# Rebalancing the causal mask, the key and query splits and the row-maximum negation across the PE, Vector, Scalar and GpSimd engines

A Trainium2 kernel in raw Bass, reviewed for correctness before it was run.

## The reference

~~~python
import numpy as np
import jax
import jax.numpy as jnp
def _softmax(x, axis=-1):
    return jax.nn.softmax(x, axis=axis)
def _gelu(x):
    return jax.nn.gelu(x, approximate=True)
def _silu(x):
    return jax.nn.silu(x)
def _sigmoid(x):
    return jax.nn.sigmoid(x)
def _layernorm(x, axis=-1, eps=1e-05):
    m = jnp.mean(x, axis=axis, keepdims=True)
    v = jnp.var(x, axis=axis, keepdims=True)
    return (x - m) / jnp.sqrt(v + eps)
def _scatter_add(tgt, idx, src, axis=0):
    return tgt.at[idx].add(src)
def _segment_sum(src, seg, n):
    return jax.ops.segment_sum(src, seg, n)
kernel_name = 'mk_macaron_d1_jaxref_r8_602ba0'
def setup_inputs(seed: int=0):
    np.random.seed(seed)
    _w = jnp.asarray
    def _L0_attn_setup():
        import jax, jax.numpy as jnp
        import numpy as np
        N_EMBD = 128
        N_HEAD = 16
        HEAD_DIM = N_EMBD // N_HEAD
        LATENT_DIM = N_EMBD // 2
        B, T = (4, 256)
        key = jax.random.key(seed)
        ks = jax.random.split(key, 5)
        def init(k, fan_in, fan_out):
            bound = 1.0 / np.sqrt(fan_in)
            return jax.random.uniform(k, (fan_in, fan_out), jnp.float32, -bound, bound)
        return {'x': jax.random.normal(ks[0], (B, T, N_EMBD), jnp.float32), 'Wc_down': init(ks[1], N_EMBD, LATENT_DIM), 'Wq_up': init(ks[2], LATENT_DIM, N_EMBD), 'Wkv_up': init(ks[3], LATENT_DIM, 2 * HEAD_DIM), 'Wc_proj': init(ks[4], N_EMBD, N_EMBD)}
    _L0_attn_in = _L0_attn_setup()
    def _L0_ffn_setup():
        import jax, jax.numpy as jnp
        import numpy as np
        B, N, D = (4, 256, 128)
        SPARSITY = 0.01
        key = jax.random.key(seed)
        k1, k2, k3 = jax.random.split(key, 3)
        x = jax.random.normal(k1, (B, N, D), dtype=jnp.float32)
        spatial = jax.random.normal(k2, (D, D), dtype=jnp.float32) * 0.02
        freq = jnp.fft.fft(spatial, axis=-1)
        k = int(D * SPARSITY)
        mag = jnp.abs(freq)
        kth = jax.lax.top_k(mag, k)[0][:, -1:]
        w_sparse = jnp.where(mag >= kth, freq, 0.0 + 0j)
        bias = jax.random.normal(k3, (D,), dtype=jnp.float32) * 0.01
        return {'x': x, 'w_freq_real': jnp.real(w_sparse).astype(jnp.float32), 'w_freq_imag': jnp.imag(w_sparse).astype(jnp.float32), 'bias': bias}
    _L0_ffn_in = _L0_ffn_setup()
    _d = {'L0_attn_x': _L0_attn_in['x'], 'L0_attn_Wc_down': _L0_attn_in['Wc_down'], 'L0_attn_Wq_up': _L0_attn_in['Wq_up'], 'L0_attn_Wkv_up': _L0_attn_in['Wkv_up'], 'L0_attn_Wc_proj': _L0_attn_in['Wc_proj'], 'L0_ffn_w_freq_real': _L0_ffn_in['w_freq_real'], 'L0_ffn_w_freq_imag': _L0_ffn_in['w_freq_imag'], 'L0_ffn_bias': _L0_ffn_in['bias']}
    _x0 = _d['L0_attn_x']
    _d['L0_attn_x'] = jax.random.normal(jax.random.fold_in(jax.random.key(seed), 1), (4, 1024, 128), dtype=_x0.dtype)
    del _x0
    return _d
def reference(L0_attn_x, L0_attn_Wc_down, L0_attn_Wq_up, L0_attn_Wkv_up, L0_attn_Wc_proj, L0_ffn_w_freq_real, L0_ffn_w_freq_imag, L0_ffn_bias):
    def _L0_attn_ref(x, Wc_down, Wq_up, Wkv_up, Wc_proj):
        import jax, jax.numpy as jnp
        import numpy as np
        N_EMBD = 128
        N_HEAD = 16
        HEAD_DIM = N_EMBD // N_HEAD
        LATENT_DIM = N_EMBD // 2
        B, T = (4, 256)
        Bsz, Tlen, C = x.shape
        latent = x @ Wc_down
        q = (latent @ Wq_up).reshape(Bsz, Tlen, N_HEAD, HEAD_DIM)
        kv = latent @ Wkv_up
        k, v = (kv[..., :HEAD_DIM], kv[..., HEAD_DIM:])
        scale = 1.0 / np.sqrt(HEAD_DIM)
        att = jnp.einsum('bthd,bsd->bhts', q, k) * scale
        causal = jnp.tril(jnp.ones((Tlen, Tlen), dtype=bool))
        att = jnp.where(causal[None, None], att, -jnp.inf)
        att = jax.nn.softmax(att, axis=-1)
        y = jnp.einsum('bhts,bsd->bthd', att, v).reshape(Bsz, Tlen, C)
        return y @ Wc_proj
    def _L0_ffn_ref(x, w_freq_real, w_freq_imag, bias):
        import jax, jax.numpy as jnp
        import numpy as np
        B, N, D = (4, 256, 128)
        SPARSITY = 0.01
        w = jax.lax.complex(w_freq_real, w_freq_imag)
        x_freq = jnp.fft.fft(x, axis=-1)
        y_freq = jnp.einsum('bnd,do->bno', x_freq, w)
        y = jnp.real(jnp.fft.ifft(y_freq, axis=-1))
        return y + bias
    x = L0_attn_x
    x = x + 0.5 * _L0_ffn_ref(_layernorm(x, axis=-1), L0_ffn_w_freq_real, L0_ffn_w_freq_imag, L0_ffn_bias)
    x = x + _L0_attn_ref(_layernorm(x, axis=-1), L0_attn_Wc_down, L0_attn_Wq_up, L0_attn_Wkv_up, L0_attn_Wc_proj)
    x = x + 0.5 * _L0_ffn_ref(_layernorm(x, axis=-1), L0_ffn_w_freq_real, L0_ffn_w_freq_imag, L0_ffn_bias)
    return x
_drawn_inputs = setup_inputs
def setup_inputs(seed=0):
    import zlib
    import numpy as np
    out = dict(_drawn_inputs(seed))
    spreads = {}
    factors = {'L0_attn_Wc_down': 4.031,
     'L0_attn_Wq_up': 8.0,
     'L0_attn_Wkv_up': 3.8,
     'L0_attn_Wc_proj': 3.942,
     'L0_ffn_bias': 6.128}
    for name, (base, spread) in spreads.items():
        noise = np.random.default_rng([zlib.crc32(name.encode()), seed]).standard_normal(out[name].shape)
        drawn = base * np.exp(spread * noise) if base else spread * noise
        out[name] = jnp.asarray(drawn.astype(out[name].dtype))
    for name, factor in factors.items():
        out[name] = (out[name] * factor).astype(out[name].dtype)
    return out
~~~

## The kernel before

This version passed the check below.

Parts that the change does not touch are left out, as marked.

~~~python
import itertools
from contextlib import ExitStack
import numpy as np
import concourse.bass as bass
from concourse import mybir
B, T, D = 4, 1024, 128
HEADS, HD, LATENT = 16, 8, 64
P = 128
BLK = 512
BLOCKS = B * T // BLK
TILES = BLK // P
GH = 4
GROUPS = HEADS // GH
UNITS = B * GROUPS
PARTS = 3
ROWS = PARTS * PARTS * HD
ROWS_MAX = ROWS + PARTS
ROWS_ALL = 96
NT = T // P
PROBS = 4
SLOTS = 4
LEAD = 18
LOAD_SPAN, LOAD_AHEAD = 4.2, 5.0
HALVED = (0, UNITS - 1)
FAST = {("ln1a", 0), ("ln1a", 1), ("ln2a", 0), ("ln3a", BLOCKS - 1)}
EPS = 1e-5
RSQRT_BITS = float(0x5F3759DF)
SCALE = 1.0 / float(np.sqrt(HD))
HIDE = -1e38
C_ID, C_COS, C_SIN, C_NSIN, C_CAUSAL, C_ALL = 0, 128, 256, 384, 512, 640
def constants():
    c = np.zeros((P, C_ALL), np.float64)
    j = np.arange(P)
    turn = 2 * np.pi * (np.outer(j, j) % P) / P
    c[:, C_ID:C_ID + P] = np.eye(P)
    c[:, C_COS:C_COS + P] = np.cos(turn)
    c[:, C_SIN:C_SIN + P] = np.sin(turn)
    c[:, C_NSIN:C_NSIN + P] = -np.sin(turn)
    c[:, C_CAUSAL:C_CAUSAL + P] = np.where(j[:, None] > j[None, :], HIDE, 0.0)
    return c.astype(np.float32)
def sweep1_tiles():
    out = []
    for tb in range(NT):
        keys = P * (tb + 1)
        for lo in range(0, keys, 512):
            width = min(512, keys - lo)
            heads = min(512 // width, GH // 2 if tb == 0 else GH)
            out += [(tb, lo, width, h, heads, lo + width == keys) for h in range(0, GH, heads)]
    return out
# ... lines 50 to 67 left out
CHUNKS, GROUP = s2_groups()
# ... lines 69 to 74 left out
ST = s2_tiles()
ST_UPTO = [sum(t[0] <= s for t in ST) for s in range(len(GROUP))]
LAST_ST = {(u, c): max(n for n, t in enumerate(ST) if GROUP[t[0]][1:3] == (u, c)) + 1
           for u in range(UNITS) for c in range(2)}
def max_count(u, part):
    before = sum(2 if v in HALVED else 1 for v in range(u % SLOTS, u, SLOTS))
    return 16 * (before + (part + 1 if u in HALVED else 1))
SECOND = {("zT", 1), ("ffn", 1), ("kv", 0), ("kT", 0)}
PRO_STEPS = ["ln1a", "ln1b", "zT", "ffn", "ln2a", "ln2b", "z2T", "q", "kv", "kT"]
EPI_STEPS = ["yT", "proj", "ln3a", "ln3b", "z3T", "ffn3"]
PE_STEP = {"zT": .87, "ffn": .87, "z2T": .87, "q": .87, "kv": .45, "kT": .23, "proj": .87, "z3T": .87, "ffn3": .87, "mT": .06}
DVE_STEP = {"ln1a": 2.0, "ffn": .75, "ln2a": 2.0, "q": 1.25, "kv": 1.0, "proj": .75,
            "ln3a": 2.0, "ffn3": .8, "mT": .3, "sel": .75, "yT": 1.9, "max": .25}
ACT_STEP = {"ln1b": 1.1, "ln2b": 1.1, "ln3b": 1.1, "zT": .62, "z2T": .62, "z3T": .62, "q": .62, "kv": .5, "kT": .75}
POOL_STEP = {"max": 1.5, "ln1a": 5.4, "ln2a": 4.1, "ln3a": 5.4, "q": 1.2}
HAND = .2
WARM_STEP, WARM_FILL = .24, 4
LOAD_STEP, STORE_STEP, MAX_STEP = 6.0, 7.0, 2.5
def start_items():
    out = [("do", "ln1a", 0), ("do", "ln1b", 0), ("do", "ln1a", 1)]
    out += [("job", "zT", 0), ("post", "zT", 0), ("do", "ln1b", 1), ("fill", 10), ("job", "ffn", 0), ("job", "zT", 1), ("post", "zT", 1)]
    out += [("fill", 6), ("job", "ffn", 1), ("post", "ffn", 0), ("do", "ln2a", 0), ("do", "ln2b", 0)]
    out += [("fill", 24), ("job", "z2T", 0), ("post", "z2T", 0), ("post", "ffn", 1), ("do", "ln2a", 1)]
    out += [("fill", 8), ("job", "q", 0), ("post", "q", 0), ("job", "kv", 0), ("post", "kv", 0), ("fill", 20)]
    out += [("job", "kT", 0), ("post", "kT", 0), ("do", "ln2b", 1), ("job", "z2T", 1), ("post", "z2T", 1)]
    return out
class Plan:
# ... lines 102 to 120 left out
    def at(self, when, what):
        self.events.append((when, next(self.order), what))
    def on_dve(self, ready, took):
        self.dve = max(self.dve, ready) + took
        return self.dve
    def on_act(self, ready, took):
        self.act = max(self.act, ready) + took
        return self.act
    def on_pool(self, ready, took):
        self.pool = max(self.pool, ready) + took
        return self.pool
    def chain(self, steps, j, finish, when):
# ... lines 133 to 145 left out
                self.chain(rest, j, finish, done)
            self.at(when, do)
            return
        def after(done):
            if name == "q":
                stored = self.on_pool(done, POOL_STEP["q"])
                self.at(stored, lambda: self.store(j))
            if name == "kv":
                self.v_at[j] = done
            if name == "kT":
                self.k_at[j] = done
            self.chain(rest, j, finish, done)
        self.job(when, 1, name, j, 0, after)
    def job(self, when, rank, name, key, m, after):
        self.at(when, lambda: self.jobs.append((rank, next(self.order), name, key, m, after)))
    def run_job(self, entry):
        self.jobs.remove(entry)
        rank, _, name, key, m, after = entry
        self.items.append(("job", name, key))
# ... lines 165 to 188 left out
    def load_half(self, u, c):
# ... lines 190 to 196 left out
        else:
            self.items.append(("sp", "load_q", u, c))
            self.load_end = max(self.load_end + LOAD_SPAN, self.pe + LOAD_STEP)
            self.q_at[u, c] = self.load_end
    def maxima(self, u, part):
        self.items.append(("max", u, part))
        done = self.on_pool(self.on_dve(self.dve, DVE_STEP["max"]) + .1, POOL_STEP["max"]) + .1
        def after(done):
            self.items.append(("sp", "max", u, part))
            for c in range(2) if part == 2 else (part,):
# ... lines 207 to 216 left out
        if (u, int(late)) not in self.q_at or 2 * b + late not in self.k_at:
            return None
        free = self.red_end[n - 3] + .1 if n >= 3 else 0.0
        return max(free, self.q_at[u, int(late)], self.k_at[2 * b + late])
    def run_s1(self):
        n = self.n_s1
        u, t = S1_ORDER[n]
        tb, lo, width, h0, heads, diagonal = S1[t]
        self.items.append(("s1", n, u, t))
        self.pe += heads * (width / 2400 + .005 + (.058 if diagonal else 0))
        self.red_end.append(self.on_dve(self.pe + HAND, .09 + heads * width / 960))
        self.n_s1 += 1
        if u in HALVED and t == N1_HALF - 1:
            self.maxima(u, 0)
        if t == N1 - 1:
            self.maxima(u, 1 if u in HALVED else 2)
    def st_ready(self):
        n = self.n_st
        if n >= len(ST):
            return None
# ... lines 237 to 349 left out
def macaron_program(nc, x, w_down, w_q, w_kv, w_proj, w_real, w_imag, bias, consts, out):
    f32, bf16 = mybir.dt.float32, mybir.dt.bfloat16
    i32 = mybir.dt.int32
    ALU, ACT, AX = mybir.AluOpType, mybir.ActivationFunctionType, mybir.AxisListType
    x_blk = x.rearrange("b (h n p) c -> (b h) p n c", n=TILES, p=P)
    out_blk = out.rearrange("b (h n p) c -> (b h) p n c", n=TILES, p=P)
    q_dram = nc.dram_tensor("q_parts_dram", [B, 2, GROUPS, PARTS, HD * GH, BLK], bf16, kind="Internal").ap()
# ... lines 357 to 359 left out
    with ctx:
        def sb(name, shape, dt=f32):
            return ctx.enter_context(nc.sbuf_tensor(name, shape, dt))
        def bank(name):
            return ctx.enter_context(nc.psum_tensor(name, [P, 512], f32))
        def sem(name):
            return ctx.enter_context(nc.semaphore(name))
        const = sb("const", [P, C_ALL])
        ident, cos, sin, nsin, causal = (
            const[:, c:c + P] for c in (C_ID, C_COS, C_SIN, C_NSIN, C_CAUSAL))
        ident16 = sb("ident16", [P, P], bf16)
        ones16 = sb("ones16", [P, P], bf16)
        causal16 = sb("causal16", [P, P], bf16)
        wr, wi = sb("wr", [P, D]), sb("wi", [P, D])
        wd, wq, wkv = sb("wd", [P, LATENT]), sb("wq", [LATENT, D]), sb("wkv", [LATENT, 2 * HD])
        wp = sb("wp", [P, D])
        bias_half = sb("bias_half", [P, D])
        bias_in = sb("bias_in", [P, D])
        ab = sb("ab", [P, 2 * D])
        m_half = sb("m_half", [P, D])
        wdT = sb("wdT", [LATENT, P])
        w_dq, w_dkv = sb("w_dq", [P, D]), sb("w_dkv", [P, 2 * HD])
        q_sb = sb("q_sb", [ROWS_MAX, SLOTS, 2, GH, BLK], bf16)
# ... lines 383 to 385 left out
        probs = sb("probs", [P, PROBS, GH, 512])
        def twice(name, shape, dt=f32):
            return [sb(f"{name}{m}", shape, dt) for m in range(2)]
        o_sb, mT = twice("o_sb", [P, 512]), twice("mT", [PARTS * GH * NT, P], bf16)
        rec = sb("rec", [P, GROUPS, NT * 2])
        y_sb = sb("y_sb", [P, NT * 2, 32])
        o_turned = twice("o_turned", [P, GROUPS, NT * 2, 32])
        mx = sb("mx", [P, 2, 2, GH, NT // 2])
        mx_pair = sb("mx_pair", [P, 2, 2, GH, NT // 2])
        m_rest = sb("m_rest", [P, 2, GH, NT // 2])
        m_parts = sb("m_parts", [P, PARTS, 2, GH, NT // 2], bf16)
        m_rest_half = sb("m_rest_half", [P, 1, GH, NT // 2])
        m_parts_half = sb("m_parts_half", [P, PARTS, 1, GH, NT // 2], bf16)
        xb, z1, z2 = (twice(n, [P, TILES, D]) for n in ("xb", "z1", "z2"))
        z1T, z2T = twice("z1T", [P, BLK]), twice("z2T", [P, BLK])
        q_parts, q_rest = twice("q_parts", [P, PARTS, BLK], bf16), twice("q_rest", [P, BLK])
        k_cols = twice("k_cols", [P, TILES, PARTS, PARTS, HD], bf16)
        k_rest = twice("k_rest", [P, TILES, HD])
        x2b, z3, out_sb = (sb(n, [P, TILES, D]) for n in ("x2b", "z3", "out_sb"))
        yT, z3T = sb("yT", [P, BLK]), sb("z3T", [P, BLK])
        stats, mv, rstd, var_eps, guess_bits, newton, shift = {}, {}, {}, {}, {}, {}, {}
        for n in (1, 2, 3):
            for m in range(2):
                stats[n, m], mv[n, m] = sb(f"stats{n}{m}", [P, TILES, 6]), sb(f"mv{n}{m}", [P, TILES, 2])
                rstd[n, m], var_eps[n, m] = sb(f"rstd{n}{m}", [P, TILES]), sb(f"var_eps{n}{m}", [P, TILES])
                guess_bits[n, m] = sb(f"guess_bits{n}{m}", [P, TILES], i32)
                shift[n, m] = sb(f"shift{n}{m}", [P, TILES])
# ... lines 413 to 421 left out
        q_loaded = [[sem(f"q_loaded{n}_{c}") for c in range(2)] for n in range(SLOTS)]
        max_loaded = [sem(f"max_loaded{n}") for n in range(SLOTS)]
        q_direct, q_stored, out_stored = sem("q_direct"), sem("q_stored"), sem("out_stored")
        masks_ready, ones_ready, bias_ready = sem("masks_ready"), sem("ones_ready"), sem("bias_ready")
        z_ready, mv_ready, rstd_ready = ({n: sem(f"{name}{n}") for n in (1, 2, 3)}
                                         for name in ("z_ready", "mv_ready", "rstd_ready"))
        xb_ready, x2_ready, x2b_ready = sem("xb_ready"), sem("x2_ready"), sem("x2b_ready")
        q1_ready, q2_ready, q_ready = sem("q1_ready"), sem("q2_ready"), sem("q_ready")
        q2_first, q1_first = sem("q2_first"), sem("q1_first")
        kc_ready, k_ready, v_ready = sem("kc_ready"), sem("k_ready"), sem("v_ready")
        misc_free = [sem(f"misc_free{m}") for m in range(2)]
        misc_act = [sem(f"misc_act{m}") for m in range(2)]
        misc_dve = [sem(f"misc_dve{m}") for m in range(2)]
        s1_ready, s1_free = sem("s1_ready"), sem("s1_free")
        st_ready, exp_done = sem("st_ready"), sem("exp_done")
        pv_done, o_taken, o_seen, yT_ready = sem("pv_done"), sem("o_taken"), sem("o_seen"), sem("yT_ready")
        mx_ready, m_ready, mT_ready, out_ready = sem("mx_ready"), sem("m_ready"), sem("mT_ready"), sem("out_ready")
        chain, pool_chain, fill_ready = sem("chain"), sem("pool_chain"), sem("fill_ready")
        block = ctx.enter_context(nc.Block())
# ... lines 441 to 452 left out
        def _(sp):
# ... lines 454 to 457 left out
            def store_q(j):
                sp.wait_ge(q_ready, seen(q_ready))
                for a in range(PARTS):
                    sp.dma_start(
                        q_dram[j // 2, j % 2, :, a, :, :], q_parts[side("q", j)][:, a, :]).then_inc(q_stored, 16)
                stored[0] += 16 * PARTS
            def load_half(u, c):
                src = q_dram[u // GROUPS, c, u % GROUPS]
                sp.dma_start(q_sb[0:ROWS, u % SLOTS, c, :, :].rearrange("p h t -> p (h t)"),
                             src.rearrange("a (d h) t -> (a d) (h t)", h=GH).unsqueeze(0)
                             .broadcast_to([PARTS, PARTS * HD, GH * BLK])).then_inc(q_loaded[u % SLOTS][c], 16)
            def load_q(u, c):
                sp.wait_ge(q_stored, 16 * PARTS * (2 * (u // GROUPS) + c + 1))
                if u >= SLOTS:
                    sp.wait_ge(exp_done, LAST_ST[u - SLOTS, c])
                load_half(u, c)
            def max_rows(u, part, turn):
                sp.wait_ge(mT_ready, seen(mT_ready))
                slot = u % SLOTS
# ... lines 477 to 479 left out
                else:
                    sp.dma_start(q_sb[ROWS:ROWS_MAX, slot, part, :, :].rearrange("a h t -> a (h t)"),
                                 mT[turn][0:PARTS * GH * NT // 2, :]).then_inc(max_loaded[slot], 16)
            def store_out(j):
                sp.wait_ge(out_ready, seen(out_ready))
                sp.dma_start(out_blk[j], out_sb[:, :, :]).then_inc(out_stored, 16)
            load_x(0)
            sp.dma_start(const[:, :], consts).then_inc(w_loaded, 16)
            sp.dma_start(wd[:, :], w_down).then_inc(w_loaded, 16)
            load_x(1)
            sp.dma_start(wkv[:, :], w_kv).then_inc(w_loaded, 16)
            for h in range(GH):
                sp.dma_start(wp[32 * h:32 * h + 32, :],
                             w_proj.rearrange("(g h d) c -> h g d c", g=GROUPS, h=GH)[h]).then_inc(wp_loaded, 16)
            for j in range(2, BLOCKS):
                load_x(j)
# ... lines 496 to 517 left out
        def _(pe):
# ... lines 519 to 550 left out
            def free(m):
                if in_use[m]:
                    pe.wait_ge(misc_free[m], seen(misc_free[m]))
                in_use[m] = False
            def job(name, key):
# ... lines 556 to 566 left out
                elif name == "proj":
                    pe.wait_ge(wp_loaded, 16 * GH)
                    pe.wait_ge(yT_ready, seen(yT_ready))
                    by_tile(yT, wp[:, :], D, at, misc_dve)
# ... lines 571 to 575 left out
                elif name == "kT":
                    if key == 0:
                        pe.wait_ge(masks_ready, 1)
                    pe.wait_ge(kc_ready, seen(kc_ready))
                    for n in range(TILES):
                        last = nc.tensor.transpose(
# ... lines 582 to 591 left out
            def sweep1(n, u, t):
# ... lines 593 to 595 left out
                if t == 0:
                    if u == 0:
                        pe.wait_ge(q_direct, 16 * PARTS * PARTS)
                    else:
                        pe.wait_ge(q_loaded[slot][0], 16 * (u // SLOTS) + (16 if slot else 0))
                    pe.wait_ge(k_ready, 2 * b + 1)
                if t == N1_HALF:
                    pe.wait_ge(k_ready, 2 * b + 2)
                    pe.wait_ge(q_loaded[slot][1], 16 * (u // SLOTS + 1))
                if n >= 3:
                    pe.wait_ge(s1_free, n - 2)
                ps = s1p[n % 3]
                for e in range(heads):
                    last = mm(ps[:, e * width:(e + 1) * width], queries[:, h0 + e, at:at + P],
                              k_sb[0:ROWS, b, lo:lo + width], start=True, stop=not diagonal)
                    if diagonal:
                        last = mm(ps[:, (e + 1) * width - P:(e + 1) * width], causal16[:, :],
                                  ident16[:, :], start=False, stop=True)
                last.then_inc(s1_ready, 1)
            exps = [0]
            def exp_until(n):
                if n > exps[0]:
                    pe.wait_ge(exp_done, n)
                    exps[0] = n
            def scores(n):
# ... lines 621 to 668 left out
        def _(act):
            seen = counter()
            copy = nc.scalar.copy
            dots = [0]
            def dot(s):
                dots[0] = (dots[0] + 1) % 64
                copy(act_dot[:, dots[0]:dots[0] + 1], const[0:1, 0:1]).then_inc(s, 1)
            def post(name, key):
                m = side(name, key)
# ... lines 678 to 680 left out
                bank_ = misc_of[at]
                act.wait_ge(misc_act[at], seen(misc_act[at]))
                if name in ("zT", "z2T"):
                    copy((z1T if name == "zT" else z2T)[m][:, :], bank_[:, :]).then_inc(misc_free[at], 1)
                elif name == "z3T":
                    copy(z3T[:, :], bank_[:, :]).then_inc(misc_free[at], 1)
                elif name == "q":
                    if key >= 2:
                        act.wait_ge(q_stored, 16 * PARTS * key)
                    if key == 2:
                        act.wait_ge(q_direct, 16 * PARTS * PARTS)
                    ins = copy(q_parts[m][:, 0, :], bank_[:, :])
                    ins.then_inc(q1_ready, 1)
                    if key == 0:
                        act.wait_ge(q1_ready, 1)
                        for b in range(PARTS):
                            row = HD * PARTS * b
                            nc.scalar.dma_start(q_sb[row:row + HD, 0, 0, :, :], q_parts[0][0:GH * HD, 0, :]
                                                ).then_inc(q_direct, 16)
                elif name == "kv":
                    if key == 0:
                        act.wait_ge(ones_ready, 1)
                    copy(v_sb[:, key // 2, TILES * (key % 2):TILES * (key % 2 + 1), 0:HD],
                         bank_[:, 0:TILES * 2 * HD].rearrange("p (n c) -> p n c", c=2 * HD)[:, :, HD:]
                         ).then_inc(q1_ready, 1)
                    dot(v_ready)
                    if key == 0:
                        act.wait_ge(q_ready, 1)
                        row = HD * (PARTS * 2 + 2)
                        nc.scalar.dma_start(q_sb[row:row + HD, 0, 0, :, :], q_parts[0][0:GH * HD, 2, :]
                                            ).then_inc(q_direct, 16)
                elif name == "kT":
                    copy(k_sb[0:ROWS, key // 2, BLK * (key % 2):BLK * (key % 2 + 1)],
                         bank_[:, :].bitcast(bf16)[0:ROWS, 0:BLK]).then_inc(k_ready, 1)
                    dot(misc_free[at])
            def normalise(name, j):
                m, n = side(name, j), int(name[2])
                act.wait_ge(rstd_ready[n], seen(rstd_ready[n]))
                dst = (z1[m], z2[m], z3)[n - 1]
                for t in range(TILES):
                    ins = nc.scalar.activation(dst[:, t, :], x_sb[j][:, t, :], ACT.Identity,
                                               bias=shift[n, m][:, t:t + 1], scale=rstd[n, m][:, t:t + 1])
                ins.then_inc(z_ready[n], 1)
            nc.scalar.dma_start(bias_in[:, :], bias.unsqueeze(0).broadcast_to([P, D])).then_inc(bias_loaded, 16)
            for dst, src in ((wr[:, :], w_real), (wi[:, :], w_imag), (wq[:, :], w_q)):
                nc.scalar.dma_start(dst, src).then_inc(w_loaded, 16)
            act.wait_ge(w_loaded, 6 * 16)
            copy(act_dot[:, 0:1], const[0:1, 0:1])
            for item in start + plan:
                if item[0] == "st":
# ... lines 731 to 733 left out
                    if h0 == 0 and s >= PROBS:
                        act.wait_ge(pv_done, s - PROBS + 1)
                    act.wait_ge(st_ready, n + 1)
                    nc.scalar.activation(
                        probs[:, s % PROBS, h0:h0 + per, 0:w],
                        st[n % 3][:, 0:per * w].rearrange("p (e w) -> p e w", e=per),
                        ACT.Exp, scale=SCALE).then_inc(exp_done, 1)
                elif item[0] == "take":
                    last = max(s for s, g in enumerate(GROUP) if g[0] == item[1])
                    act.wait_ge(pv_done, last + 1)
                    if item[1] >= 2:
                        act.wait_ge(o_seen, item[1] - 1)
                    copy(o_sb[item[1] % 2][:, :], o_ps[:, :]).then_inc(o_taken, 1)
                elif item[0] == "post":
                    post(*item[1:])
# ... lines 749 to 751 left out
        def _(dve):
            seen = counter()
            v = nc.vector
            def linked(ins):
                ins.then_inc(chain, 1)
                dve.wait_ge(chain, seen(chain))
            dots = [0]
            def dot(s):
                dots[0] = (dots[0] + 1) % 64
                v.memset(dve_dot[:, dots[0]:dots[0] + 1], 0.0).then_inc(s, 1)
# ... lines 762 to 787 left out
            def attention_rows(u, c):
                n, g = CHUNKS.index((u, c)), u % GROUPS
                dve.wait_ge(o_taken, n + 1)
                if g == 0:
                    assert u // GROUPS == turned_back[c]
                v.transpose(o_turned[c][:, g, :, :].rearrange("p n c -> p (n c)"), o_sb[n % 2][:, :]).then_inc(o_seen, 1)
            turned_back = [0, 0]
            def block_rows(j):
                o = o_turned[j % 2]
                turned_back[j % 2] += 1
                dve.wait_ge(o_seen, CHUNKS.index((GROUPS * (j // 2) + GROUPS - 1, j % 2)) + 1)
                linked(v.reciprocal(rec[:, :, :], o[:, :, :, HD]))
                linked(v.tensor_tensor(y_sb[:, :, :].rearrange("p n (g d) -> p n g d", g=GROUPS),
# ... lines 801 to 804 left out
            def do(name, j):
# ... lines 806 to 811 left out
                elif name == "ln1a":
                    dve.wait_ge(x_loaded[j], 16)
                    statistics(x_sb[j], 1, m, ("ln1a", j) in FAST)
                elif name == "ln2a":
# ... lines 816 to 819 left out
            def post(name, key):
# ... lines 821 to 823 left out
                at = place(name, key)
                bank_ = misc_of[at]
                if name == "ffn":
                    dve.wait_ge(xb_ready, seen(xb_ready))
                    dve.wait_ge(misc_dve[at], seen(misc_dve[at]))
                    linked(v.tensor_tensor(flat(x_sb[key]), bank_[:, :], flat(xb[m]), ALU.add))
                    dot(misc_free[at])
                elif name == "q":
                    dve.wait_ge(q1_ready, seen(q1_ready))
                    linked(v.tensor_tensor(q_rest[m][:, :], bank_[:, :], q_parts[m][:, 0, :], ALU.subtract))
                    second = v.tensor_copy(q_parts[m][:, 1, :], q_rest[m][:, :])
                    if key == 0:
                        linked(second)
                        dot(q2_first)
                        v.tensor_tensor(q_parts[m][:, 2, :], q_rest[m][:, :], q_parts[m][:, 1, :],
                                        ALU.subtract).then_inc(q_ready, 1)
                    else:
                        second.then_inc(q2_ready, 1)
                    dot(misc_free[at])
                elif name == "kv":
                    dve.wait_ge(q1_ready, seen(q1_ready))
                    k_ps = bank_[:, 0:TILES * 2 * HD].rearrange("p (n c) -> p n c", c=2 * HD)[:, :, 0:HD]
                    def rows(t):
                        return t.unsqueeze(2).broadcast_to([P, TILES, PARTS, HD])
                    linked(v.tensor_copy(k_cols[m][:, :, 0, :, :], rows(k_ps)))
                    linked(v.tensor_tensor(k_rest[m][:, :, :], k_ps, k_cols[m][:, :, 0, 0, :], ALU.subtract))
                    dot(misc_free[at])
                    linked(v.tensor_copy(k_cols[m][:, :, 1, :, :], rows(k_rest[m][:, :, :])))
                    v.tensor_tensor(k_cols[m][:, :, 2, :, :], rows(k_rest[m][:, :, :]),
                                    k_cols[m][:, :, 1, :, :], ALU.subtract).then_inc(kc_ready, 1)
                elif name == "proj":
                    dve.wait_ge(misc_dve[at], seen(misc_dve[at]))
                    linked(v.tensor_tensor(flat(x_sb[key]), bank_[:, :], flat(x_sb[key]), ALU.add))
                    dot(misc_free[at])
                    dot(x2_ready)
                elif name == "ffn3":
                    dve.wait_ge(x2b_ready, seen(x2b_ready))
                    dve.wait_ge(misc_dve[at], seen(misc_dve[at]))
                    if key:
                        dve.wait_ge(out_stored, 16 * key)
                    v.tensor_tensor(flat(out_sb), bank_[:, :], flat(x2b), ALU.add).then_inc(misc_free[at], 1)
                    dot(out_ready)
                elif name == "mT":
                    u, part = key
                    rows_ = PARTS * GH * NT if part == 2 else PARTS * GH * NT // 2
                    dve.wait_ge(misc_dve[at], seen(misc_dve[at]))
                    turn = turns[0]
                    turns[0] += 1
                    if turn >= 2:
                        u_past, part_past = max_order[turn - 2]
                        dve.wait_ge(max_loaded[u_past % SLOTS], max_count(u_past, part_past))
                    v.tensor_copy(mT[turn % 2][0:rows_, :], misc[:, 0:64].bitcast(bf16)[0:rows_, :]
                                  ).then_inc(misc_free[at], 1)
                    dot(mT_ready)
            max_order = [item[2:] for item in plan if item[0] == "sp" and item[1] == "max"]
            def sweep1_max(n, u, t):
                tb, lo, width, h0, heads, diagonal = S1[t]
                dst = mx[:, u % 2, 0, h0:h0 + heads, tb] if tb < NT // 2 else (
                    mx_pair[:, u % 2, lo // 512, h0:h0 + heads, tb - NT // 2])
                dve.wait_ge(s1_ready, n + 1)
                v.tensor_reduce(dst, s1p[n % 3][:, 0:heads * width].rearrange("p (e w) -> p e w", e=heads),
                                axis=AX.X, op=ALU.max, negate=True).then_inc(s1_free, 1)
            def max_parts(u, part):
                m = u % 2
                if part:
                    dot(chain)
                    dve.wait_ge(chain, seen(chain))
                    v.tensor_tensor(mx[:, m, 1, :, :], mx_pair[:, m, 0, :, :], mx_pair[:, m, 1, :, :], ALU.min
                                    ).then_inc(mx_ready, 1)
                else:
                    dot(mx_ready)
            do("ln1a", 0)
            dve.wait_ge(bias_loaded, 16)
            linked(v.tensor_scalar(bias_half[:, :], bias_in[:, :], 0.5, None, ALU.mult))
            dot(bias_ready)
            dve.wait_ge(misc_dve[0], seen(misc_dve[0]))
            v.tensor_copy(ab[:, :], misc[:, 0:2 * P])
            v.tensor_copy(wdT[:, :], misc[0:LATENT, 2 * P:3 * P]).then_inc(misc_free[0], 1)
            dve.wait_ge(misc_dve[0], seen(misc_dve[0]))
            v.tensor_scalar(m_half[:, :], misc[:, 0:P], 0.5 / D, None, ALU.mult)
            v.tensor_copy(w_dq[:, :].rearrange("p (g d h) -> p g d h", g=GROUPS, d=HD),
                          misc[:, P:2 * P].rearrange("p (g h d) -> p g d h", g=GROUPS, d=HD))
            v.tensor_copy(w_dkv[:, :], misc[:, 2 * P:2 * P + 2 * HD]).then_inc(misc_free[0], 1)
            do("ln1a", 1)
            dve.wait_ge(w_loaded, 6 * 16)
            v.tensor_copy(ident16[:, :], ident)
            linked(v.tensor_copy(causal16[:, :], causal))
            dot(masks_ready)
            for item in start[3:] + plan:
                if item[0] == "s1":
                    sweep1_max(*item[1:])
                elif item[0] == "max":
                    max_parts(*item[1:])
                elif item[0] == "do":
                    do(*item[1:])
                elif item[0] == "post":
                    post(*item[1:])
        @block.gpsimd
        def _(pool):
            seen = counter()
            g = nc.gpsimd
            def with_bias(dst, src, ready):
                g.tensor_tensor(dst[:, :, :], src[:, :, :],
                                bias_half[:, :].unsqueeze(1).broadcast_to([P, TILES, D]), ALU.add
                                ).then_inc(ready, 1)
            def inverse_deviation(n, m):
                ln = n, m
                pool.wait_ge(mv_ready[n], seen(mv_ready[n]))
                a, b = newton[ln][:, 0, :], newton[ln][:, 1, :]
                g.tensor_scalar(shift[ln][:, :], mv[ln][:, :, 0], -1.0, None, ALU.mult).then_inc(pool_chain, 1)
                for step in range(3):
                    pool.wait_ge(pool_chain, seen(pool_chain))
                    g.tensor_tensor(a, rstd[ln][:, :], rstd[ln][:, :], ALU.mult).then_inc(pool_chain, 1)
                    pool.wait_ge(pool_chain, seen(pool_chain))
                    g.tensor_tensor(b, a, var_eps[ln][:, :], ALU.mult).then_inc(pool_chain, 1)
                    pool.wait_ge(pool_chain, seen(pool_chain))
                    g.tensor_scalar(a, b, -0.5, 1.5, ALU.mult, ALU.add).then_inc(pool_chain, 1)
                    pool.wait_ge(pool_chain, seen(pool_chain))
                    g.tensor_tensor(rstd[ln][:, :], rstd[ln][:, :], a, ALU.mult).then_inc(pool_chain, 1)
                pool.wait_ge(pool_chain, seen(pool_chain))
                g.tensor_tensor(shift[ln][:, :], shift[ln][:, :], rstd[ln][:, :], ALU.mult
                                ).then_inc(rstd_ready[n], 1)
            splits = [0]
            def max_parts(u, part):
                m = u % 2
                if part == 2:
                    negative, parts, rest = mx[:, m, :, :, :], m_parts, m_rest
                else:
                    negative = mx[:, m, part:part + 1, :, :]
                    parts, rest = m_parts_half, m_rest_half
                if splits[0]:
                    pool.wait_ge(mT_ready, splits[0])
                splits[0] += 1
                pool.wait_ge(mx_ready, splits[0])
                g.tensor_copy(parts[:, 0, :, :, :], negative).then_inc(pool_chain, 1)
                pool.wait_ge(pool_chain, seen(pool_chain))
                g.tensor_tensor(rest[:, :, :, :], negative, parts[:, 0, :, :, :], ALU.subtract).then_inc(pool_chain, 1)
                pool.wait_ge(pool_chain, seen(pool_chain))
                g.tensor_copy(parts[:, 1, :, :, :], rest[:, :, :, :]).then_inc(pool_chain, 1)
                pool.wait_ge(pool_chain, seen(pool_chain))
                g.tensor_tensor(parts[:, 2, :, :, :], rest[:, :, :, :], parts[:, 1, :, :, :], ALU.subtract
                                ).then_inc(m_ready, 1)
            g.memset(ones16[:, :], 1.0).then_inc(fill_ready, 1)
            pool.wait_ge(fill_ready, 1)
            g.memset(v_sb[:, :, :, :], 0.0).then_inc(pool_chain, 1)
            pool.wait_ge(pool_chain, seen(pool_chain))
            g.memset(v_sb[:, :, :, HD:HD + 1], 1.0).then_inc(pool_chain, 1)
            pool.wait_ge(pool_chain, seen(pool_chain))
            g.memset(k_sb[64:ROWS_ALL, :, :], 1.0).then_inc(ones_ready, 1)
            pool.wait_ge(ones_ready, 1)
            pool.wait_ge(bias_ready, 1)
            for item in start + plan:
                if item[0] == "max":
# ... lines 977 to 983 left out
                if name == "ln1a":
                    pool.wait_ge(x_loaded[j], 16)
                    with_bias(xb[m], x_sb[j], xb_ready)
                    if (name, j) not in FAST:
                        inverse_deviation(1, m)
                elif name == "ln2a" and (name, j) not in FAST:
                    inverse_deviation(2, m)
                elif name == "ln3a":
                    pool.wait_ge(x2_ready, seen(x2_ready))
                    with_bias(x2b, x_sb[j], x2b_ready)
                    if (name, j) not in FAST:
                        inverse_deviation(3, m)
                elif name == "q" and j:
                    pool.wait_ge(q2_ready, seen(q2_ready))
                    g.tensor_tensor(q_parts[m][:, 2, :], q_rest[m][:, :], q_parts[m][:, 1, :], ALU.subtract
                                    ).then_inc(q_ready, 1)
def kernel(L0_attn_x, L0_attn_Wc_down, L0_attn_Wq_up, L0_attn_Wkv_up, L0_attn_Wc_proj,
           L0_ffn_w_freq_real, L0_ffn_w_freq_imag, L0_ffn_bias):
    import concourse.bacc as bacc
    from concourse.bass_utils import run_bass_kernel_spmd
    nc = bacc.Bacc("TRN2", target_bir_lowering=False, num_devices=1)
    given = dict(x=L0_attn_x, w_down=L0_attn_Wc_down, w_q=L0_attn_Wq_up, w_kv=L0_attn_Wkv_up,
                 w_proj=L0_attn_Wc_proj, w_real=L0_ffn_w_freq_real, w_imag=L0_ffn_w_freq_imag,
                 bias=L0_ffn_bias, consts=constants())
    arrays, args = {}, []
    for name, a in given.items():
        a = np.ascontiguousarray(a)
        arrays[f"in_{name}"] = a
        args.append(nc.dram_tensor(f"in_{name}", a.shape, mybir.dt.from_np(a.dtype),
                                   kind="ExternalInput").ap())
    args.append(nc.dram_tensor("out", (B, T, D), mybir.dt.float32, kind="ExternalOutput").ap())
# ... lines 1015 to 1018 left out
~~~

## The change

The change takes work off the Tensor and Vector engines. For one-head diagonal tiles of the first sweep, the mask matmul is replaced by a Vector instruction that adds a mask from SBUF and takes the row maximum in one pass. The Scalar engine now stages the key/value projection in SBUF, so GpSimd can do the three-way bf16 key split, and GpSimd also takes the second query part. Row maxima are kept positive and GpSimd negates them before splitting; the planner's cost tables follow the new division.

~~~diff
--- before.py
+++ after.py
@@ -26,9 +26,10 @@
 EPS = 1e-5
 RSQRT_BITS = float(0x5F3759DF)
 SCALE = 1.0 / float(np.sqrt(HD))
 HIDE = -1e38
-C_ID, C_COS, C_SIN, C_NSIN, C_CAUSAL, C_ALL = 0, 128, 256, 384, 512, 640
+LOWEST = -3e38
+C_ID, C_COS, C_SIN, C_NSIN, C_CAUSAL, C_HIDE, C_ALL = 0, 128, 256, 384, 512, 640, 768
 def constants():
     c = np.zeros((P, C_ALL), np.float64)
     j = np.arange(P)
     turn = 2 * np.pi * (np.outer(j, j) % P) / P
@@ -36,8 +37,9 @@
     c[:, C_COS:C_COS + P] = np.cos(turn)
     c[:, C_SIN:C_SIN + P] = np.sin(turn)
     c[:, C_NSIN:C_NSIN + P] = -np.sin(turn)
     c[:, C_CAUSAL:C_CAUSAL + P] = np.where(j[:, None] > j[None, :], HIDE, 0.0)
+    c[:, C_HIDE:C_HIDE + P] = np.where(j[:, None] < j[None, :], HIDE, 0.0)
     return c.astype(np.float32)
 def sweep1_tiles():
     out = []
     for tb in range(NT):
@@ -82,12 +84,12 @@
 SECOND = {("zT", 1), ("ffn", 1), ("kv", 0), ("kT", 0)}
 PRO_STEPS = ["ln1a", "ln1b", "zT", "ffn", "ln2a", "ln2b", "z2T", "q", "kv", "kT"]
 EPI_STEPS = ["yT", "proj", "ln3a", "ln3b", "z3T", "ffn3"]
 PE_STEP = {"zT": .87, "ffn": .87, "z2T": .87, "q": .87, "kv": .45, "kT": .23, "proj": .87, "z3T": .87, "ffn3": .87, "mT": .06}
-DVE_STEP = {"ln1a": 2.0, "ffn": .75, "ln2a": 2.0, "q": 1.25, "kv": 1.0, "proj": .75,
+DVE_STEP = {"ln1a": 2.0, "ffn": .75, "ln2a": 2.0, "q": .75, "proj": .75,
             "ln3a": 2.0, "ffn3": .8, "mT": .3, "sel": .75, "yT": 1.9, "max": .25}
 ACT_STEP = {"ln1b": 1.1, "ln2b": 1.1, "ln3b": 1.1, "zT": .62, "z2T": .62, "z3T": .62, "q": .62, "kv": .5, "kT": .75}
-POOL_STEP = {"max": 1.5, "ln1a": 5.4, "ln2a": 4.1, "ln3a": 5.4, "q": 1.2}
+POOL_STEP = {"max": 1.5, "kv": 1.8, "ln1a": 5.4, "ln2a": 4.1, "ln3a": 5.4, "q": 2.3}
 HAND = .2
 WARM_STEP, WARM_FILL = .24, 4
 LOAD_STEP, STORE_STEP, MAX_STEP = 6.0, 7.0, 2.5
 def start_items():
@@ -151,8 +153,9 @@
                 stored = self.on_pool(done, POOL_STEP["q"])
                 self.at(stored, lambda: self.store(j))
             if name == "kv":
                 self.v_at[j] = done
+                done = self.on_pool(done, POOL_STEP["kv"]) + .1
             if name == "kT":
                 self.k_at[j] = done
             self.chain(rest, j, finish, done)
         self.job(when, 1, name, j, 0, after)
@@ -222,10 +225,10 @@
         n = self.n_s1
         u, t = S1_ORDER[n]
         tb, lo, width, h0, heads, diagonal = S1[t]
         self.items.append(("s1", n, u, t))
-        self.pe += heads * (width / 2400 + .005 + (.058 if diagonal else 0))
-        self.red_end.append(self.on_dve(self.pe + HAND, .09 + heads * width / 960))
+        self.pe += heads * (width / 2400 + .005 + (.058 if diagonal and heads > 1 else 0))
+        self.red_end.append(self.on_dve(self.pe + HAND, (.18 if diagonal and heads == 1 else .09) + heads * width / 960))
         self.n_s1 += 1
         if u in HALVED and t == N1_HALF - 1:
             self.maxima(u, 0)
         if t == N1 - 1:
@@ -369,8 +372,9 @@
             const[:, c:c + P] for c in (C_ID, C_COS, C_SIN, C_NSIN, C_CAUSAL))
         ident16 = sb("ident16", [P, P], bf16)
         ones16 = sb("ones16", [P, P], bf16)
         causal16 = sb("causal16", [P, P], bf16)
+        hide, masked = sb("hide", [P, BLK]), sb("masked", [P, 3, BLK])
         wr, wi = sb("wr", [P, D]), sb("wi", [P, D])
         wd, wq, wkv = sb("wd", [P, LATENT]), sb("wq", [LATENT, D]), sb("wkv", [LATENT, 2 * HD])
         wp = sb("wp", [P, D])
         bias_half = sb("bias_half", [P, D])
@@ -393,15 +397,16 @@
         mx = sb("mx", [P, 2, 2, GH, NT // 2])
         mx_pair = sb("mx_pair", [P, 2, 2, GH, NT // 2])
         m_rest = sb("m_rest", [P, 2, GH, NT // 2])
         m_parts = sb("m_parts", [P, PARTS, 2, GH, NT // 2], bf16)
+        m_whole, m_whole_half = sb("m_whole", [P, 2, GH, NT // 2]), sb("m_whole_half", [P, 1, GH, NT // 2])
         m_rest_half = sb("m_rest_half", [P, 1, GH, NT // 2])
         m_parts_half = sb("m_parts_half", [P, PARTS, 1, GH, NT // 2], bf16)
         xb, z1, z2 = (twice(n, [P, TILES, D]) for n in ("xb", "z1", "z2"))
         z1T, z2T = twice("z1T", [P, BLK]), twice("z2T", [P, BLK])
         q_parts, q_rest = twice("q_parts", [P, PARTS, BLK], bf16), twice("q_rest", [P, BLK])
         k_cols = twice("k_cols", [P, TILES, PARTS, PARTS, HD], bf16)
-        k_rest = twice("k_rest", [P, TILES, HD])
+        k_rest, kv_sb = twice("k_rest", [P, TILES, HD]), twice("kv_sb", [P, TILES, 2 * HD])
         x2b, z3, out_sb = (sb(n, [P, TILES, D]) for n in ("x2b", "z3", "out_sb"))
         yT, z3T = sb("yT", [P, BLK]), sb("z3T", [P, BLK])
         stats, mv, rstd, var_eps, guess_bits, newton, shift = {}, {}, {}, {}, {}, {}, {}
         for n in (1, 2, 3):
@@ -427,8 +432,9 @@
                                          for name in ("z_ready", "mv_ready", "rstd_ready"))
         xb_ready, x2_ready, x2b_ready = sem("xb_ready"), sem("x2_ready"), sem("x2b_ready")
         q1_ready, q2_ready, q_ready = sem("q1_ready"), sem("q2_ready"), sem("q_ready")
         q2_first, q1_first = sem("q2_first"), sem("q1_first")
+        kv_ready = sem("kv_ready")
         kc_ready, k_ready, v_ready = sem("kc_ready"), sem("k_ready"), sem("v_ready")
         misc_free = [sem(f"misc_free{m}") for m in range(2)]
         misc_act = [sem(f"misc_act{m}") for m in range(2)]
         misc_dve = [sem(f"misc_dve{m}") for m in range(2)]
@@ -606,10 +612,11 @@
                     pe.wait_ge(s1_free, n - 2)
                 ps = s1p[n % 3]
                 for e in range(heads):
                     last = mm(ps[:, e * width:(e + 1) * width], queries[:, h0 + e, at:at + P],
-                              k_sb[0:ROWS, b, lo:lo + width], start=True, stop=not diagonal)
-                    if diagonal:
+                              k_sb[0:ROWS, b, lo:lo + width], start=True,
+                              stop=not diagonal or heads == 1)
+                    if diagonal and heads > 1:
                         last = mm(ps[:, (e + 1) * width - P:(e + 1) * width], causal16[:, :],
                                   ident16[:, :], start=False, stop=True)
                 last.then_inc(s1_ready, 1)
             exps = [0]
@@ -699,11 +706,14 @@
                                                 ).then_inc(q_direct, 16)
                 elif name == "kv":
                     if key == 0:
                         act.wait_ge(ones_ready, 1)
-                    copy(v_sb[:, key // 2, TILES * (key % 2):TILES * (key % 2 + 1), 0:HD],
-                         bank_[:, 0:TILES * 2 * HD].rearrange("p (n c) -> p n c", c=2 * HD)[:, :, HD:]
-                         ).then_inc(q1_ready, 1)
+                    kv_ps = bank_[:, 0:TILES * 2 * HD].rearrange("p (n c) -> p n c", c=2 * HD)
+                    if key >= 2:
+                        act.wait_ge(kc_ready, key - 1)
+                    copy(kv_sb[m][:, :, :], kv_ps).then_inc(kv_ready, 1)
+                    copy(v_sb[:, key // 2, TILES * (key % 2):TILES * (key % 2 + 1), 0:HD], kv_ps[:, :, HD:]
+                         ).then_inc(misc_free[at], 1)
                     dot(v_ready)
                     if key == 0:
                         act.wait_ge(q_ready, 1)
                         row = HD * (PARTS * 2 + 2)
@@ -829,29 +839,20 @@
                     linked(v.tensor_tensor(flat(x_sb[key]), bank_[:, :], flat(xb[m]), ALU.add))
                     dot(misc_free[at])
                 elif name == "q":
                     dve.wait_ge(q1_ready, seen(q1_ready))
-                    linked(v.tensor_tensor(q_rest[m][:, :], bank_[:, :], q_parts[m][:, 0, :], ALU.subtract))
-                    second = v.tensor_copy(q_parts[m][:, 1, :], q_rest[m][:, :])
+                    if key >= 2:
+                        dve.wait_ge(q_ready, key - 1)
+                    rest = v.tensor_tensor(q_rest[m][:, :], bank_[:, :], q_parts[m][:, 0, :], ALU.subtract)
                     if key == 0:
-                        linked(second)
+                        linked(rest)
+                        linked(v.tensor_copy(q_parts[m][:, 1, :], q_rest[m][:, :]))
                         dot(q2_first)
                         v.tensor_tensor(q_parts[m][:, 2, :], q_rest[m][:, :], q_parts[m][:, 1, :],
                                         ALU.subtract).then_inc(q_ready, 1)
                     else:
-                        second.then_inc(q2_ready, 1)
+                        rest.then_inc(q2_ready, 1)
                     dot(misc_free[at])
-                elif name == "kv":
-                    dve.wait_ge(q1_ready, seen(q1_ready))
-                    k_ps = bank_[:, 0:TILES * 2 * HD].rearrange("p (n c) -> p n c", c=2 * HD)[:, :, 0:HD]
-                    def rows(t):
-                        return t.unsqueeze(2).broadcast_to([P, TILES, PARTS, HD])
-                    linked(v.tensor_copy(k_cols[m][:, :, 0, :, :], rows(k_ps)))
-                    linked(v.tensor_tensor(k_rest[m][:, :, :], k_ps, k_cols[m][:, :, 0, 0, :], ALU.subtract))
-                    dot(misc_free[at])
-                    linked(v.tensor_copy(k_cols[m][:, :, 1, :, :], rows(k_rest[m][:, :, :])))
-                    v.tensor_tensor(k_cols[m][:, :, 2, :, :], rows(k_rest[m][:, :, :]),
-                                    k_cols[m][:, :, 1, :, :], ALU.subtract).then_inc(kc_ready, 1)
                 elif name == "proj":
                     dve.wait_ge(misc_dve[at], seen(misc_dve[at]))
                     linked(v.tensor_tensor(flat(x_sb[key]), bank_[:, :], flat(x_sb[key]), ALU.add))
                     dot(misc_free[at])
@@ -880,16 +881,20 @@
                 tb, lo, width, h0, heads, diagonal = S1[t]
                 dst = mx[:, u % 2, 0, h0:h0 + heads, tb] if tb < NT // 2 else (
                     mx_pair[:, u % 2, lo // 512, h0:h0 + heads, tb - NT // 2])
                 dve.wait_ge(s1_ready, n + 1)
-                v.tensor_reduce(dst, s1p[n % 3][:, 0:heads * width].rearrange("p (e w) -> p e w", e=heads),
-                                axis=AX.X, op=ALU.max, negate=True).then_inc(s1_free, 1)
+                if diagonal and heads == 1:
+                    v.tensor_tensor_reduce(masked[:, n % 3, 0:width], s1p[n % 3][:, 0:width], hide[:, BLK - width:BLK],
+                                           1.0, LOWEST, ALU.add, ALU.max, dst).then_inc(s1_free, 1)
+                else:
+                    v.tensor_reduce(dst, s1p[n % 3][:, 0:heads * width].rearrange("p (e w) -> p e w", e=heads),
+                                    axis=AX.X, op=ALU.max).then_inc(s1_free, 1)
             def max_parts(u, part):
                 m = u % 2
                 if part:
                     dot(chain)
                     dve.wait_ge(chain, seen(chain))
-                    v.tensor_tensor(mx[:, m, 1, :, :], mx_pair[:, m, 0, :, :], mx_pair[:, m, 1, :, :], ALU.min
+                    v.tensor_tensor(mx[:, m, 1, :, :], mx_pair[:, m, 0, :, :], mx_pair[:, m, 1, :, :], ALU.max
                                     ).then_inc(mx_ready, 1)
                 else:
                     dot(mx_ready)
             do("ln1a", 0)
@@ -906,8 +911,10 @@
             v.tensor_copy(w_dkv[:, :], misc[:, 2 * P:2 * P + 2 * HD]).then_inc(misc_free[0], 1)
             do("ln1a", 1)
             dve.wait_ge(w_loaded, 6 * 16)
             v.tensor_copy(ident16[:, :], ident)
+            v.memset(hide[:, 0:BLK - P], 0.0)
+            v.tensor_copy(hide[:, BLK - P:BLK], const[:, C_HIDE:C_HIDE + P])
             linked(v.tensor_copy(causal16[:, :], causal))
             dot(masks_ready)
             for item in start[3:] + plan:
                 if item[0] == "s1":
@@ -946,19 +953,21 @@
             splits = [0]
             def max_parts(u, part):
                 m = u % 2
                 if part == 2:
-                    negative, parts, rest = mx[:, m, :, :, :], m_parts, m_rest
+                    largest, whole, parts, rest = mx[:, m, :, :, :], m_whole, m_parts, m_rest
                 else:
-                    negative = mx[:, m, part:part + 1, :, :]
-                    parts, rest = m_parts_half, m_rest_half
+                    largest = mx[:, m, part:part + 1, :, :]
+                    whole, parts, rest = m_whole_half, m_parts_half, m_rest_half
                 if splits[0]:
                     pool.wait_ge(mT_ready, splits[0])
                 splits[0] += 1
                 pool.wait_ge(mx_ready, splits[0])
-                g.tensor_copy(parts[:, 0, :, :, :], negative).then_inc(pool_chain, 1)
+                g.tensor_scalar(whole[:, :, :, :], largest, -1.0, None, ALU.mult).then_inc(pool_chain, 1)
                 pool.wait_ge(pool_chain, seen(pool_chain))
-                g.tensor_tensor(rest[:, :, :, :], negative, parts[:, 0, :, :, :], ALU.subtract).then_inc(pool_chain, 1)
+                g.tensor_copy(parts[:, 0, :, :, :], whole[:, :, :, :]).then_inc(pool_chain, 1)
+                pool.wait_ge(pool_chain, seen(pool_chain))
+                g.tensor_tensor(rest[:, :, :, :], whole[:, :, :, :], parts[:, 0, :, :, :], ALU.subtract).then_inc(pool_chain, 1)
                 pool.wait_ge(pool_chain, seen(pool_chain))
                 g.tensor_copy(parts[:, 1, :, :, :], rest[:, :, :, :]).then_inc(pool_chain, 1)
                 pool.wait_ge(pool_chain, seen(pool_chain))
                 g.tensor_tensor(parts[:, 2, :, :, :], rest[:, :, :, :], parts[:, 1, :, :, :], ALU.subtract
@@ -992,10 +1001,28 @@
                     pool.wait_ge(x2_ready, seen(x2_ready))
                     with_bias(x2b, x_sb[j], x2b_ready)
                     if (name, j) not in FAST:
                         inverse_deviation(3, m)
+                elif name == "kv":
+                    pool.wait_ge(kv_ready, j + 1)
+                    def rows(t):
+                        return t.unsqueeze(2).broadcast_to([P, TILES, PARTS, HD])
+                    keys = kv_sb[m][:, :, 0:HD]
+                    g.tensor_copy(k_cols[m][:, :, 0, :, :], rows(keys)).then_inc(pool_chain, 1)
+                    pool.wait_ge(pool_chain, seen(pool_chain))
+                    g.tensor_tensor(k_rest[m][:, :, :], keys, k_cols[m][:, :, 0, 0, :], ALU.subtract
+                                    ).then_inc(pool_chain, 1)
+                    pool.wait_ge(pool_chain, seen(pool_chain))
+                    g.tensor_copy(k_cols[m][:, :, 1, :, :], rows(k_rest[m][:, :, :])).then_inc(pool_chain, 1)
+                    pool.wait_ge(pool_chain, seen(pool_chain))
+                    g.tensor_tensor(k_cols[m][:, :, 2, :, :], rows(k_rest[m][:, :, :]),
+                                    k_cols[m][:, :, 1, :, :], ALU.subtract).then_inc(kc_ready, 1)
                 elif name == "q" and j:
                     pool.wait_ge(q2_ready, seen(q2_ready))
+                    if j >= 2:
+                        pool.wait_ge(q_stored, 16 * PARTS * j)
+                    g.tensor_copy(q_parts[m][:, 1, :], q_rest[m][:, :]).then_inc(pool_chain, 1)
+                    pool.wait_ge(pool_chain, seen(pool_chain))
                     g.tensor_tensor(q_parts[m][:, 2, :], q_rest[m][:, :], q_parts[m][:, 1, :], ALU.subtract
                                     ).then_inc(q_ready, 1)
 def kernel(L0_attn_x, L0_attn_Wc_down, L0_attn_Wq_up, L0_attn_Wkv_up, L0_attn_Wc_proj,
            L0_ffn_w_freq_real, L0_ffn_w_freq_imag, L0_ffn_bias):
~~~

## The check

The check is the build for the chip, then a run in the instruction-level simulator with its race detector on. The run must end, and the outputs must be finite and agree with the reference within bounds. The ways it can end:

A. it passes
B. a data race: two accesses to the same memory (SBUF, PSUM or DRAM) that nothing orders, a PSUM bank conflict among them
C. a semaphore race: a wait that different increments can meet, or an increment or clear that is not ordered with a wait and can change what the wait sees
D. deadlock or hang: instructions wait on each other for ever, whether the build finds the cycle, the simulator stops, or the run times out
E. NaN or inf turns up in an output or on the way
F. wrong values: finite, but they differ from the reference by more than the check allows
G. a read of memory that was never written or still holds another tile's data, or an access out of bounds
H. the build refuses the kernel: no space, an operand or instruction that the hardware rules do not allow, or a check of the builder such as low-precision accumulation
I. the chip stops the program with an error

## The review, before the run

**Masked maximum.** `diagonal and heads == 1` occurs at tb 2, 3, 6 and 7, with widths 384 and 512.
- `hide[:, BLK - width:BLK]` therefore ends in the 128 mask columns, with zeros before them.
- The mask hides key > query, with queries on partitions. The old `causal16.T @ ident16` gave the same pattern.
- The matmul keeps `start=True` and now has `stop=True`. Tiles with several heads keep their second matmul.
- `dst` has shape [P, 1]. Score plus -1e38 stays finite, and `LOWEST` is below any masked value.
- `hide` is written before `linked(v.tensor_copy(causal16...))`, whose wait covers the earlier in-order writes. The `w_loaded` wait of 6*16 covers the wider `const`.

**Scratch `masked[:, n % 3]`.** Tile n+3 rewrites the slot of tile n. DVE first waits for `s1_ready` n+4, which PE posts only after `s1_free` n+1. The rewrite is therefore ordered by the same loop that guards `s1p`.

**Maxima sign.** Both reduce paths now give +max, and the pair combine is `ALU.max`. Pool multiplies by -1 into `m_whole` or `m_whole_half`, whose shapes match `largest`. Four `pool_chain` increments meet four waits, and `m_ready` still ends the sequence. `mx` is now read only by the first Pool instruction, so its reuse at unit u+2 is no tighter than before.

**kv path.** GpSimd has no PSUM access (the Trainium skill, "PSUM — Partial Sum Buffer"), so `kv_sb` is required.
- The first ACT copy posts `kv_ready`. The second posts `misc_free[at]` and, completing in order, covers both bank reads. That is one release per use, as before.
- `kv_sb[m]` is rewritten at key after `kc_ready` reaches key-1, meaning Pool finished key-2; where block key-1 used the same slot, the order comes from the `kc_ready` wait in PE's kT job of key-1, which stands before PE kv(key) and `misc_act`. For key 2 the value is 1.
- - `k_cols[m]` reuse is ordered by PE's kT of the last block on that slot, PE kv(j), `misc_act`, ACT, `kv_ready`, then Pool. `k_rest` reuse follows from the `kc_ready` wait in PE's kT job, which stands before PE kv(j).
- Pool has three chain increments and three waits. Every dependent read is waited on, and the data stays within a partition.
- `q1_ready` loses both its kv increment and its kv wait, so `seen(q1_ready)` still counts one per q.

**q path.** For key >= 1, `rest` posts `q2_ready`; Pool writes parts 1 and 2 and posts `q_ready`.
- `q_rest[m]` is rewritten after `q_ready` >= key-1. Its first increment is DVE's for block 0. Pool's for block 1 needs a later DVE instruction, so the increments keep a fixed order.
- `q_parts[m][:, 1, :]` is guarded by `q_stored >= 16 * PARTS * j`, the threshold ACT already waited for. The direct DMA reads of block 0 are covered through ACT's `q_direct` wait at key 2.
- Block 0 keeps its linked sequence and `q2_first`.

**Deadlock.** All engines follow one item list. Pool's kv and q(key-2) precede the new ACT and DVE waits for key. A cycle would need Pool stuck at a `max` item whose earlier `mT` job comes after a kT that needs the same Pool. That means `mT` delayed across most of a unit: 39 tiles, or 27 between the second part of unit 0 and the maximum of unit 1. The modelled Pool backlog does not suggest this.

**Space.** `hide` adds 2 KiB, `masked` 6 KiB and `const` 0.5 KiB. With the staging tiles, about 9 KiB per partition is added. An estimate of the visible and inferred tensors is near 180 KiB, against about 208 KiB usable (the Trainium skill, "SBUF — State Buffer").

**Least trust.** The positional call `v.tensor_tensor_reduce(..., 1.0, LOWEST, ALU.add, ALU.max, dst)` is new to the kernel, so its argument order and the builder's acceptance are unproven here. The omitted Pool dispatch lines must also let `("post", "kv", j)` through. They already admit `("post", "q", j)`, so a general filter on "do" and "post" is likely. The hidden planner must also tolerate the missing `DVE_STEP["kv"]`. It already copes with `zT`, which has no such entry.

Chances: A 0.71, B 0.07, C 0.03, D 0.06, E 0.01, F 0.04, G 0.01, H 0.06, I 0.01.

Forecast: A

## The result

The version passed the check. It also gave the right result on a Trainium2 chip.

## Which parts matter

Each of these was run through the same check:

- the change without its part at lines 910 to 998 (from `linked(v.tensor_copy(causal16[:, :], causal))`) of the kernel before: deadlocked ("DeadlockException: Deadlock detected! / simulate(): machine quiescent with 49 timeline(s) still parked — deadlock: /   core 0 I-10545: parked on DeviceAcquire { device: Engine { engine: DVE, component: WAIT_STAGE }, role: OTHER, parts: DeviceParts { mask: 65535, mode: 0 } }")

## Why

The version passed the check and gave the right result on a Trainium2 chip. The riskiest places hold as follows.

**Key split moved to Pool.** GpSimd has no PSUM access (the Trainium skill, "PSUM — Partial Sum Buffer"), so ACT first copies the bank out with `copy(kv_sb[m][:, :, :], kv_ps).then_inc(kv_ready, 1)`.
- Pool waits `pool.wait_ge(kv_ready, j + 1)`, one increment per block.
- Pool's three `pool_chain` increments meet three waits, and its last instruction posts `kc_ready`.
- - For key 2, ACT rewrites `kv_sb[m]` only after `act.wait_ge(kc_ready, key - 1)`: the value 1 means block 0 is split.
- The bank is released once, by ACT's second copy, where DVE's `dot(misc_free[at])` stood before.

**What the run with a part left out shows.** That part holds the setting of `hide`, Pool's negation, Pool's `kv` branch and Pool's new query copy. Without it the run deadlocked.
- In the start list `("post", "kv", 0)` stands before `("job", "kT", 0)`.
- PE, the waiter, stops in that kT job at `pe.wait_ge(kc_ready, seen(kc_ready))`. The increment should come earlier in the list, from Pool's `kv` post.
- With DVE's `kv` branch deleted and Pool's absent, no printed line raises `kc_ready`. Without kT there is no `k_ready`, and the first sweep cannot begin.
- The message names a parked DVE instruction, one of 49 timelines. It does not name the semaphore, so this chain comes from the code.

**Counts on shared semaphores.** The kv copy no longer raises `q1_ready`, and DVE no longer waits on it there. Had the increment stayed, kv 0 could have met DVE's wait for q 1 before that block's first part was written (not run). Had `misc_free[at]` not moved to ACT, a later PE job on that bank would wait short of one count (not run).

**Query split.** Pool now writes parts 1 and 2 for every block but the first. For key 2 and later, ACT already waits `q_stored, 16 * PARTS * key` before the copy that posts `q1_ready`. DVE waits for that copy and Pool waits for DVE's `q2_ready`. The new waits on `q_ready` and `q_stored` therefore repeat an order that exists; runs without them were not made.

**Masked maximum.** Diagonal tiles with one head are those of tb 2, 3, 6 and 7, of width 384 or 512.
- `hide[:, BLK - width:BLK]` ends in the 128 mask columns, with zeros before them.
- PE masks when `diagonal and heads > 1` and DVE when `diagonal and heads == 1`, so each diagonal tile is masked exactly once, and `stop=` closes the group.
- Tile n+3 reuses `masked[:, n % 3]` only after PE's wait for `s1_free` n+1.
- A mask with queries and keys exchanged would spoil the maxima (not run).

**Sign.** `negate=True` is gone, the pair combine is `ALU.max`, and Pool multiplies by -1, which is exact. Keeping `ALU.min` would take the smaller of the two half maxima (not run).

The evidence does not separate the items inside the omitted part. The deadlock came before any first-sweep tile could read `hide`, so that run says nothing of the mask, the negation or the query copy.

## On a chip

This version also gave the right result on a chip, so the simulator pass is not the only evidence; the number of runs and the timing are not shown. Same-engine hazards are worth a look in the code: the Trainium skill, "VectorE: DVE Perf Modes", says back-to-back Vector instructions without a semaphore can read stale data on silicon. In the code, `linked` on the `causal16` copy, which follows the two writes of `hide`, puts a semaphore wait between them and the first masked maximum.

## The review in hindsight

The forecast A was right. The step that decided it was the count of the kv path: one `kv_ready` per block, `misc_free[at]` moved to ACT as a single release, `kc_ready` as the guard for `kv_sb`, and `q1_ready` losing its kv increment and its kv wait together. The run with the part left out fits that account, since removing Pool's `kv` branch leaves `kc_ready` without a producer.

The places of least trust were sensibly chosen and are closed by the pass: the positional `v.tensor_tensor_reduce` call was accepted, and the omitted Pool dispatch lines do let the `kv` post through.

One point can be added. The review says "`q_rest[m]` is rewritten after `q_ready` >= key-1" and rightly gives those increments a fixed order. ACT's older `q_stored` wait, through `q1_ready`, already puts that rewrite after the previous block's stores, so the new wait carries no weight alone.

## What to carry to other kernels

When a stage moves from one engine to another, list every semaphore the old code raised or waited on and find its new producer and consumer, with the count per trip. A wait whose only producer was dropped stops the kernel, as the run with the part left out did, and the instruction in the deadlock message need not be the wait that started it. When a mask moves between engines, check that the two sides' conditions divide the tiles between them, so that each tile is masked exactly once. Work moved to GpSimd needs its PSUM inputs copied to SBUF first, and the reuse of that staging buffer must be ordered after its last read, by a new wait or by an order that exists.
